# A change to a kernel

A Trainium2 kernel in raw Bass. Each change is traced through the code before it is run; then its result is given, and at the end why.

## The inputs

From the reference program:

~~~python
kernel_name = 'mk_hybrid_d1_jaxref_r4_32e7fc'
~~~

The reference program's inputs, by name, type and shape:

~~~text
L0_attn_a_x: float32 [4, 512, 512]
L0_attn_a_w_in: float32 [6144, 512]
L0_attn_a_w_out: float32 [512, 2048]
L0_attn_b_Wqa: float32 [512, 384]
L0_attn_b_Wqb: float32 [384, 2048]
L0_attn_b_Wkva: float32 [512, 192]
L0_attn_b_Wkvb: float32 [128, 3072]
L0_attn_b_Wo: float32 [2048, 512]
L0_ffn_gate_w: float32 [512, 8]
L0_ffn_w1: float32 [8, 512, 256]
L0_ffn_b1: float32 [8, 256]
L0_ffn_w2: float32 [8, 256, 512]
L0_ffn_b2: float32 [8, 512]
L0_ffn_shared_w1: float32 [512, 512]
L0_ffn_shared_b1: float32 [512]
L0_ffn_shared_w2: float32 [512, 512]
L0_ffn_shared_b2: float32 [512]
~~~

## The kernel

This version passes the check below. Parts that the changes do not touch are left out, as marked.

~~~python
from contextlib import ExitStack
import numpy as np
import concourse.bass as bass
from concourse import mybir
F32 = mybir.dt.float32
F32R = mybir.dt.float32r
BF16 = mybir.dt.bfloat16
I32 = mybir.dt.int32
U32 = mybir.dt.uint32
ALU = mybir.AluOpType
ACT = mybir.ActivationFunctionType
AX = mybir.AxisListType
P = 128
D = 512
KD = D // P
B = 4
S = 512
NT = S // P
H = 16
# ... lines 20 to 22 left out
KQ = 3
# ... lines 24 to 27 left out
TILES = B * S * 2 // P + E - 1
# ... lines 29 to 31 left out
STARTS = [0, 2 * NT, 3 * NT, TOKENS]
GROUPS = len(STARTS) - 1
GT = 2 * NT
WCOLS = 2 * (1024 + 1024)
SLOT = WCOLS + 264
HF = 256
KH = HF // P
# ... lines 39 to 42 left out
HI, LO = 0, 1
# ... lines 44 to 46 left out
S_AT = [0, 128, 384, 768]
S_COLS = 1280
def product(nc, out, hi, lo, mov_hi, mov_lo, first, last):
    nc.tensor.matmul(out, hi, mov_hi, start=first, stop=False)
    nc.tensor.matmul(out, hi, mov_lo, start=False, stop=False)
    return nc.tensor.matmul(out, lo, mov_hi, start=False, stop=last)
# ... lines 53 to 124 left out
    at = (slice(None), b, slice(None), slice(t * P, t * P + P))
# ... lines 126 to 141 left out
        last = nc.tensor.transpose(norm_bank(m, r, b, t)[:, k * P:k * P + P],
                                   normal_rows(m, r, b, t)[:, k * P:k * P + P], m.ident[:, :])
# ... lines 144 to 179 left out
def attend_tensor(nc, pe, m, a, mla, input_ready, first=nothing, after=nothing):
# ... lines 181 to 213 left out
    def output(v, slot, tiles):
        if tiles[0] == 0:
            pe.wait_ge(a.o_lo, v + 1)
        for t in tiles:
            ge(pe, a.y_added, NT * v + t - 1)
            at = slice(t * P, t * P + P)
            product(nc, m.bank[6 + t % 2][:, :], m.o[HI][:, at], m.o[LO][:, at],
                    m.wo[HI][:, slot, :], m.wo[LO][:, slot, :], True, True).then_inc(a.y_done, 1)
# ... lines 222 to 257 left out
    def project_v(s, h, b, half):
        pe.wait_ge(a.k_lo if half else a.q_lo, s + 1)
        for i in range(2):
            t = 2 * half + i
            for k in range(KD):
                if b == 0 and half == 0 and i == 0 and k % 2 == 0:
                    pe.wait_ge(a.vw_lo, h + 1 + k // 2)
                w_hi, w_lo = value_weights(m, k // 2)
# ... lines 266 to 270 left out
    def combine(s, h):
        pe.wait_ge(a.w_lo, parts * h + 3)
        pe.wait_ge(a.nope_out, s + 1)
        pe.wait_ge(a.rope_out, s + 1)
        product(nc, m.bank[3][:, :], m.w[HI][:, 576:576 + DH], m.w[LO][:, 576:576 + DH],
                m.w[HI][:, 1024:1536], m.w[LO][:, 1024:1536], True, True).then_inc(a.combined, 1)
    def step(h, odd, b, n1, n2, new=True, hook=nothing):
        s = 4 * h + b
        u, v = s - 1, s - 2
        bu, slot = (b - 1) % B, slot_of(*((h, odd) if b >= 2 else before(h, odd)))
        if mla and isinstance(h, int) and h == 0:
            input_ready(b)
        if n1:
            scores(u, bu)
        if not mla and isinstance(h, int) and h == 0:
            input_ready(b)
        if new and mla:
            project_q(s, h, odd, b)
        if n2:
            if b == 2:
                pe.wait_ge(a.wo_lo, h + 1)
            output(v, slot, (0, 1))
        if new and not mla:
            project_q(s, h, odd, b)
        hook(b, 0)
        if n1:
            turn(u)
        if new:
            project_k(s, h, odd, b)
            hook(b, 1)
            if not mla:
                if not odd:
                    project_v(s, h, b, 0)
                hook(b, 2)
            elif b == 0:
                combine(s, h)
        if n2 and mla:
            output(v, slot, (2, 3))
        if n1:
            times_v(u, *((h, odd) if b else before(h, odd)), bu)
        if n2 and not mla:
            output(v, slot, (2, 3))
        if new and not mla and not odd:
            project_v(s, h, b, 1)
        hook(b, 3)
# ... lines 316 to 321 left out
    step(H, 0, 0, True, True, new=False)
    after(1)
    step(H, 0, 1, False, True, new=False)
def split_weights(nc, act, m, a, mla, h, part, again, free=nothing):
# ... lines 326 to 342 left out
def attend_scalar(nc, act, m, a, mla, free, first=nothing, mid=nothing, after=nothing, prepare=nothing):
# ... lines 344 to 360 left out
    def exps(u, b):
        for t in range(NT):
            act.wait_ge(a.masked, NT * u + t + 1)
            at = m.s[:, S_AT[t]:S_AT[t] + (t + 1) * P]
            nc.scalar.activation(at, at, ACT.Exp, bias=m.top[:, b, t:t + 1], scale=-1.0,
                                 accum_out=m.rowsum[:, b, t:t + 1]).then_inc(a.probs_ready, 1)
# ... lines 367 to 370 left out
    def step(h, odd, b, n1, new=True, mid=None, hook=nothing):
# ... lines 372 to 441 left out
    def steps(h, odd):
        begins = isinstance(h, int) and h == 0
        for b in range(B):
            step(h, odd, b, b >= 1 or not begins, hook=first if begins else nothing,
                 mid=(lambda: mid(0)) if last_head(h) and b == B - 1 else None)
    over_heads(act, mla, steps)
    after(0)
    step(H, 0, 0, True, new=False, mid=lambda: mid(1))
    after(1)
def attend_vector(nc, dve, m, a, mla, first=nothing, mid=nothing, after=nothing):
# ... lines 452 to 459 left out
    def add_output(v, b, tiles):
        for t in tiles:
            dve.wait_ge(a.y_done, NT * v + t + 1)
            xt = m.x[:, b * NT + t, :]
            nc.vector.scalar_tensor_tensor(out=xt, in0=m.bank[6 + t % 2][:, :], scalar=m.inv[:, b, t:t + 1],
                                           in1=xt, op0=ALU.mult, op1=ALU.add).then_inc(a.y_added, 1)
# ... lines 466 to 470 left out
    def rest(out, bank, hi, done):
        return nc.vector.tensor_tensor(out, bank, hi.bitcast(F32), ALU.subtract).then_inc(done, 1)
    def step(h, odd, b, n1, n2, new=True, mid=None, hook=nothing):
        s = 4 * h + b
        u, v, bu, bv = s - 1, s - 2, (b - 1) % B, (b - 2) % B
# ... lines 476 to 498 left out
        if new:
            dve.wait_ge(a.k_hi, s + 1)
            if mla:
                rest(m.xT[LO][0:HALF, b, KQ, :], m.bank[4][0:HALF, :], m.xT[HI][0:HALF, b, KQ, :], a.k_lo)
                if b == 0:
                    dve.wait_ge(a.wo_hi, h + 1)
                    flat = m.bank[3][:, :].rearrange("p (a n) -> p a n", a=1)
# ... lines 506 to 515 left out
        if new and not mla and not odd:
            for half in range(2):
                dve.wait_ge(a.v_hi, pair_values(h, odd, b) - 2 + 2 * half)
                for other in range(2):
                    hi, lo = (values_part(part, half) for part in values_of(m, other, b))
                    rest(lo, values_bank(m, half, other), hi, a.v_lo)
        hook(b, 3)
    def steps(h, odd):
        begins = isinstance(h, int) and h == 0
        for b in range(B):
            step(h, odd, b, b >= 1 or not begins, b >= 2 or not begins, hook=first if begins else nothing,
                 mid=(lambda: mid(0)) if last_head(h) and b == B - 1 else None)
    over_heads(dve, mla, steps)
    after(0)
    step(H, 0, 0, True, True, new=False, mid=lambda: mid(1))
    after(1)
    step(H, 0, 1, False, True, new=False)
# ... lines 533 to 539 left out
    at = slice(dst[0], dst[1])
# ... lines 541 to 543 left out
def attend_gpsimd(nc, pool, m, a, mla, prepare=nothing):
    def rest_w(h, part):
        rest_weights(nc, pool, m, a, mla, h, part)
    def rest_vw(h):
        for part in range(2):
            pool.wait_ge(a.vw_hi, h + part + 1)
            hi, lo = value_weights(m, part)
# ... lines 551 to 553 left out
        at = one(odd)
        nc.gpsimd.tensor_tensor(m.wo[LO][:, at, :], m.wo_raw[:, 0:D].rearrange("p (a n) -> p a n", a=1),
                                m.wo[HI][:, at, :].bitcast(F32), ALU.subtract).then_inc(a.wo_lo, 1)
    def head(h, odd):
# ... lines 558 to 568 left out
        for b in range(B):
            s = 4 * h + b
            pool.wait_ge(a.rope_out, s + 1)
            ge(pool, a.q_lo, s)
            ge(pool, a.v_lo, s)
            if b == 0:
                pool.wait_ge(a.w_lo, 3 * (h + 1))
# ... lines 576 to 591 left out
def load_head(sp, m, a, w_dram, wo_dram, h):
    sp.dma_start(m.w_raw[:, 0:w_dram.shape[2]], w_dram[one(h), :, :].rearrange("h p n -> p (h n)")).then_inc(a.w_loaded, 16)
    sp.dma_start(m.wo_raw[:, 0:D], wo_dram[one(h), :, :].rearrange("h p n -> p (h n)")).then_inc(a.wo_loaded, 16)
def load_values(sp, m, a, wv_dram, pair):
    sp.dma_start(m.vw_raw, wv_dram[one(pair), :, :].rearrange("h p (a n) -> p (h a) n", a=2)).then_inc(a.vw_loaded, 16)
def attend_sync(nc, sp, m, a, mla, w_dram, wo_dram, wv_dram=None, prepare=nothing, after=nothing):
    def head(h, odd):
        if not (isinstance(h, int) and h == 0):
            sp.wait_ge(a.w_lo, a.parts * h)
            if not mla:
                sp.wait_ge(a.wo_lo, h)
# ... lines 603 to 619 left out
PAIRS = H // 2
PAIR_PARTS = ((0, 512), (896, 1536), (512, 896), (896, 1536))
def over_pairs(eng, steps):
    steps(0)
    with eng.Fori(1, PAIRS - 1) as p:
        steps(p)
    steps(PAIRS - 1)
def first_pair(p):
    return isinstance(p, int) and p == 0
def last_pair(p):
# ... lines 630 to 635 stand in the diff
        pe.wait_ge(a.k_lo, u + 1)
        for t in range(NT):
            out, n = scores_of(m, t)
            at = slice(t * P, t * P + P)
            product(nc, out, m.q[HI][:, at], m.q[LO][:, at], m.xT[HI][:, b, KQ, 0:n], m.xT[LO][:, b, KQ, 0:n],
                    True, True).then_inc(a.scores_done, 1)
    def turn(u):
        pe.wait_ge(a.probs_ready, NT * (u + 1))
        for group in ((0,), (1,), (3, 2)):
            col = 0
            for j in group:
                for t in range(j, NT):
                    last = nc.tensor.transpose(m.bank[min(j, 2)][:, col:col + P],
                                               m.s[:, S_AT[t] + j * P:S_AT[t] + j * P + P], m.ident[:, :])
                    col += P
            last.then_inc(a.pt_done, 1)
    def times_v(u, values):
        pe.wait_ge(a.v_lo, values)
        for j in range(NT):
            if j < 3:
                pe.wait_ge(a.pt_lo, 3 * u + j + 1)
            src, q0, n = PT_MOV[j]
            at = slice(j * DH, j * DH + DH)
# ... lines 659 to 681 stand in the diff
                           m.xT[HI][:, b, k, :], m.xT[LO][:, b, k, :], k == 0, k == KQ - 1)
        last.then_inc(a.proj_done, 1)
    def project_keys(s, b):
# ... lines 685 to 729 stand in the diff
    if part == 0:
        if first_pair(p):
            free(0)
        else:
            act.wait_ge(a.keys_done, 4 * p)
            act.wait_ge(a.proj_done, 8 * p - 1)
    if part == 1 and not first_pair(p):
        act.wait_ge(a.combined, 2 * p)
    if part == 2:
        ge(act, a.proj_done, 8 * p)
    if part == 3:
        act.wait_ge(a.wo_loaded, 16 * p + 16)
        act.wait_ge(a.combined, 2 * p + 1)
    at = slice(*PAIR_PARTS[part])
    nc.scalar.activation(m.w[HI][:, at], pair_raw(m, part), ACT.Copy).then_inc(a.w_hi, 1)
def rest_pair(nc, pool, m, a, p, part):
    pool.wait_ge(a.w_hi, 4 * p + part + 1)
    at = slice(*PAIR_PARTS[part])
    nc.gpsimd.tensor_tensor(m.w[LO][:, at], pair_raw(m, part), m.w[HI][:, at].bitcast(F32),
                            ALU.subtract).then_inc(a.w_lo, 1)
def mla_scalar(nc, act, m, a, free, mid=nothing, after=nothing):
    def exps(u, odd):
        for t in range(NT):
# ... lines 753 to 763 stand in the diff
        ahead = new and b == B - 1 and odd and not last_pair(p)
        if mid:
            mid()
        if n1:
            exps(u, 1 - odd)
        if new:
            act.wait_ge(a.proj_done, s + 1)
            nc.scalar.activation(m.qf[0:HALF, :], m.bank[3][0:HALF, :], ACT.Copy).then_inc(a.nope_out, 1)
            if ahead:
# ... lines 773 to 778 stand in the diff
            if odd:
                act.wait_ge(a.scores_done, NT * s)
            else:
                act.wait_ge(a.keys_done, 4 * p + b + 1)
            nc.scalar.activation(m.xT[HI][0:HALF, b, KQ, :], m.bank[4][HALF * odd:HALF * odd + HALF, :],
                                 ACT.Copy).then_inc(a.k_hi, 1)
# ... lines 785 to 806 stand in the diff
        for b in range(B):
            for odd in range(2):
                step(p, b, odd, b + odd > 0 or not first_pair(p),
                     mid=(lambda: mid(odd)) if last_pair(p) and b == B - 1 else None)
    over_pairs(act, steps)
    after(0)
    step(PAIRS, 0, 0, True, new=False)
    after(1)
# ... lines 815 to 831 stand in the diff
            nc.vector.tensor_tensor(m.pt_lo[:, dst:dst + n], m.bank[src][:, 0:n],
# ... lines 833 to 881 stand in the diff
            for odd in range(2):
                s = 8 * p + 2 * b + odd
# ... lines 884 to 891 stand in the diff
                if ahead:
                    pool.wait_ge(a.rope_added, s + 1)
                    rest_pair(nc, pool, m, a, p + 1, 0)
                if b == 0 and not odd and not first_pair(p):
                    pool.wait_ge(a.rope_added, s + 1)
                    rest_pair(nc, pool, m, a, p, 2)
# ... lines 898 to 911 stand in the diff
    sp.dma_start(m.wo_raw[:, 0:640], wo_dram[one(p), :, :].rearrange("h p n -> p (h n)")).then_inc(a.wo_loaded, 16)
def mla_sync(nc, sp, m, a, w_dram, wo_dram):
    def pair(p):
        if not first_pair(p):
            sp.wait_ge(a.w_lo, 4 * p)
            load_pair(sp, m, a, w_dram, wo_dram, p)
    over_pairs(sp, pair)
def prepare_sync(sp, m, wr, ws, xs_d):
    blank = m.blank.rearrange("p (r d) -> p r d", r=1).to_broadcast([P, BLOCKS // PIECES, ROW])
    blanks = [t.rearrange("(h r p) d -> h p r d", p=P, h=PIECES) for t in xs_d]
    def prepare(j):
# ... lines 923 to 926 left out
        sp.dma_start(m.raw, wr[one(j), :, :].rearrange("j p n -> p (j n)")).then_inc(m.raw_loaded, 16)
        for part in blanks:
            sp.dma_start(part[one(j), :, :, :].rearrange("h p r d -> (h p) r d"), blank).then_inc(m.filled, 16)
# ... lines 930 to 936 left out
def prepare_scalar(nc, act, m, small):
    def prepare(h, odd, part):
        act.wait_ge(m.raw_loaded, 8 * twice_piece(h, odd, part) + 16)
        nc.scalar.activation(m.prep_hi_t, m.raw, ACT.Copy).then_inc(m.prep_hi, 2)
        if isinstance(h, int) and h == 0 and part == 1:
            act.wait_ge(small, SMALL)
            nc.scalar.activation(m.gw[:, :, 0:E], m.gw_raw[:, :, :], ACT.Copy).then_inc(m.gw_split, 1)
# ... lines 944 to 960 left out
def one(i):
    return slice(i, i + 1) if isinstance(i, int) else bass.ds(i, 1)
def ge(eng, sem, value):
    if not isinstance(value, int) or value > 0:
        eng.wait_ge(sem, value)
# ... lines 966 to 1019 left out
def latent_vector(nc, dve, m, l, first, begin):
# ... lines 1021 to 1026 left out
    for b in range(B):
# ... lines 1028 to 1031 left out
        for c in range(KQ + 1):
            dve.wait_ge(l.hi, (KQ + 1) * b + c + 1)
            lo, hi = (m.xT[LO][:, b, c, :], m.xT[HI][:, b, c, :]) if c < KQ else (m.ckv[LO][:, b, :], m.ckv[HI][:, b, :])
# ... lines 1035 to 1076 left out
    bank, at = (7, 256) if b < 2 else (4, 0)
    at += (b % 2) * NT * 2 * E
    return m.bank[bank][:, at:at + NT * 2 * E]
def pick_vector(nc, dve, m, g, L, q):
    count = [CHAIN * (GROUPS * L + q)]
    then = chained(dve, g.chain, count)
    n, at = group(q)
    logits, pick1, pick2 = (t[:, 0:n, :] for t in (m.logits, m.pick1, m.pick2))
    def first_of_largest(top, pick, rank):
        then(nc.vector.tensor_reduce(top, logits, axis=AX.X, op=ALU.max))
        then(nc.vector.tensor_tensor(pick, logits, wide(top), ALU.is_equal))
        then(nc.vector.tensor_tensor(pick, pick, across(m.table[:, RAMP], n), ALU.mult))
        then(nc.vector.tensor_reduce(rank, pick, axis=AX.X, op=ALU.max))
        then(nc.vector.tensor_tensor(pick, pick, wide(rank), ALU.is_equal))
    dve.wait_ge(g.logits_done, B * L + STARTS[q + 1] // NT)
    bank, first = (7, 256) if q == 0 else (4, (q - 1) * NT * 2 * E)
# ... lines 1093 to 1098 left out
    then(nc.vector.scalar_tensor_tensor(out=logits, in0=pick1, scalar=-FLT_MAX,
                                        in1=logits, op0=ALU.mult, op1=ALU.add))
# ... lines 1101 to 1105 left out
    then = chained(dve, g.chain, count)
    dve.wait_ge(g.rank_done, GROUPS * L + q + 1)
    n, at = group(q)
# ... lines 1109 to 1120 left out
    then = chained(dve, g.gated, count)
# ... lines 1122 to 1129 left out
COUNT = slice(2 * E + 16, 2 * E + 16 + TILES)
# ... lines 1131 to 1135 left out
def tables_vector(nc, dve, m, rt, L):
    count = [TABLES * L]
    then = chained(dve, rt.tabled, count)
# ... lines 1139 to 1146 left out
    tiles = m.table[:, COUNT].rearrange("p (i a) -> p i a", a=1).to_broadcast([P, TILES, E - 1])
# ... lines 1148 to 1154 left out
    then(nc.vector.scalar_tensor_tensor(out=over[:, 1, :], in0=over[:, 0, :], scalar=float(CAP // P),
                                        in1=over[:, 1, :], op0=ALU.mult, op1=ALU.add))
# ... lines 1157 to 1164 left out
HQ_SLOT = [0, 1, 0, 1, 0, 0, 1, 0]
# ... lines 1166 to 1171 left out
def ring_count(ring, L, i):
    slot = i % ring
    uses = (TILES - slot + ring - 1) // ring
    return 16 * (uses * L + i // ring + 1)
def ffn_tensor(nc, pe, m, n, f, g, rt, a, L, tail=nothing):
# ... lines 1177 to 1191 left out
    def down(v, tiles, placed=0):
# ... lines 1193 to 1252 left out
    def input_for(i):
        pe.wait_ge(rt.xs_lo, i0 + i + 1)
        ge(pe, rt.biased, i0 + i - 1)
        if i < 2:
            pe.wait_ge(f.gelu_done, KH * (s0 + B + 1))
# ... lines 1258 to 1267 left out
    def shared_added(bank):
        pe.wait_ge(f.y_added, NT * (s0 + B) + Y_BANK.index(bank) + 1)
# ... lines 1270 to 1278 left out
    def route_down(i, slot, more=False):
# ... lines 1280 to 1284 left out
        for k in range(KH):
            at = slice(k * P, k * P + P)
            w = slot[:, 2048 + k * D:2048 + k * D + D]
            wl = slot[:, 3072 + k * D:3072 + k * D + D]
# ... lines 1289 to 1293 left out
            if more and k == KH - 1:
                input_for(i + 2)
            last = nc.tensor.matmul(out, h_lo, w, start=False, stop=k == KH - 1)
        last.then_inc(rt.y_done, 1)
        return expert
    ready(1)
    pe.wait_ge(m.gw_split, 2)
# ... lines 1301 to 1307 stand in the diff
    turn_logits(1)
    norm_tile(2, 0)
    up(1, 1, 0)
    norm_tile(2, 1)
    norm_tile(2, 2)
# ... lines 1313 to 1320 left out
    pe.wait_ge(f.gelu_done, KH * (s0 + 2))
# ... lines 1322 to 1346 left out
    before, slot, coming = None, slot_for(expert_of(0)), None
    for i in range(TILES):
# ... lines 1349 to 1360 left out
        before, slot = slot, coming
# ... lines 1362 to 1377 left out
def ffn_scalar(nc, act, m, n, f, g, rt, a, L, xs_d, root=nothing, tail=nothing):
    r, s0 = 2 * L + 1, 2 * B * L
    i0 = TILES * L
    def hidden(v, j):
        s, slot = s0 + v, HQ_SLOT[v]
        act.wait_ge(f.up_done, KH * s + j + 1)
# ... lines 1384 to 1386 left out
        nc.scalar.activation(m.hid[:, j, :], m.bank[j][:, :], ACT.Gelu,
                             bias=m.b1[:, v // B, j:j + 1]).then_inc(f.gelu_done, 1)
        act.wait_ge(f.gelu_done, KH * s + j + 1)
        if j == 0 and HQ_BEFORE[v] is not None:
            act.wait_ge(f.y_done, NT * (s0 + HQ_BEFORE[v] + 1))
# ... lines 1392 to 1394 left out
        nc.scalar.activation(m.hq[HI][:, slot, j, :], m.hid[:, j, :], ACT.Copy).then_inc(f.h_hi, 1)
    def norm_tile(b, t):
        norm_tile_scalar(nc, act, m, n, r, b, t)
    def logits(b):
        act.wait_ge(g.lt_done, B * L + b + 1)
        ge(act, g.logits_done, B * L + b - 1)
        nc.scalar.activation(m.lt[b % 2], m.bank[3][0:2 * E, :], ACT.Copy).then_inc(g.lt_out, 1)
    def tag(q):
        act.wait_ge(g.chain, CHAIN * (GROUPS * L + q) + RANKED)
        n, at = group(q)
        first = STARTS[q] % GT
        nc.scalar.activation(m.rows[q > 0][:, first:first + n, D:ROW], m.meta[:, at, :], ACT.Copy).then_inc(g.tagged, 1)
    def input_hi(i):
        act.wait_ge(rt.turned, i0 + i + 1)
        ge(act, rt.up_done, i0 + i - 1)
        nc.scalar.activation(m.xsT[HI][i % 2], m.bank[T_BANK[i % 2]][:, :], ACT.Copy).then_inc(rt.xs_hi, 1)
# ... lines 1411 to 1417 left out
        nc.scalar.activation(m.hs[:, i % 2, :], m.hs[:, i % 2, :], ACT.Gelu).then_inc(rt.gelu_done, 1)
    def hidden_hi(i):
        act.wait_ge(rt.h_turned, i0 + i + 1)
        ge(act, rt.y_done, i0 + i - 1)
        nc.scalar.activation(m.hT[HI][:, i % 2, :], m.bank[H_BANK[i % 2]][:, 0:HF], ACT.Copy).then_inc(rt.h_hi, 1)
    logits(0)
# ... lines 1424 to 1433 stand in the diff
    tag(0)
    hidden(1, 1)
    norm_tile(2, 3)
    logits(2)
    norm_tile(3, 0)
# ... lines 1439 to 1450 left out
    act.wait_ge(f.h_lo, KH * (s0 + B + 1))
    act.wait_ge(f.y_done, NT * (s0 + B))
# ... lines 1453 to 1456 left out
    for i in range(TILES):
# ... lines 1458 to 1462 left out
        if i == 3:
            act.wait_ge(g.gated, 4 * L + 1)
            nc.scalar.activation(m.gap_exp[:, :], m.gap[:, :], ACT.Exp).then_inc(g.exp_done, 1)
# ... lines 1466 to 1473 left out
def ffn_vector(nc, dve, m, n, f, g, rt, a, L, stats=nothing, start=nothing, tail=nothing):
    r, s0 = 2 * L + 1, 2 * B * L
    i0 = TILES * L
    def rest(v, j):
        slot = HQ_SLOT[v]
        dve.wait_ge(f.h_hi, KH * (s0 + v) + j + 1)
        nc.vector.tensor_tensor(m.hq[LO][:, slot, j, :], m.hid[:, j, :], m.hq[HI][:, slot, j, :].bitcast(F32),
                                ALU.subtract).then_inc(f.h_lo, 1)
    def add(v, tiles=range(NT)):
# ... lines 1483 to 1485 left out
        for t in tiles:
            dve.wait_ge(f.y_done, NT * (s0 + v) + t + 1)
            xt = m.x[:, b * NT + t, :]
            nc.vector.tensor_tensor(xt, m.bank[Y_BANK[t]][:, :], xt, ALU.add).then_inc(f.y_added, 1)
# ... lines 1490 to 1495 left out
    def mark(i):
        rows = m.xs[i % RING]
        nc.vector.tensor_scalar(m.first[:, i % 2:i % 2 + 1], rows[:, D + 1:D + 2], m.esc[:, i:i + 1], -float(B * S),
                                ALU.is_equal, ALU.mult).then_inc(rt.marked, 1)
# ... lines 1500 to 1507 left out
    def bias(i, expert):
# ... lines 1509 to 1513 left out
    def output(i, expert):
        dve.wait_ge(rt.y_done, i0 + i + 1)
        if i >= Y_RING:
            dve.wait_ge(rt.y_stored[i % Y_RING], ring_count(Y_RING, L, i - Y_RING))
        nc.vector.tensor_tensor(m.yb[i % Y_RING], m.bank[OUT_BANK[i % 2]][:, :],
                                m.b2[:, bass.ds(expert % 2, 1), :].rearrange("p a n -> p (a n)"),
                                ALU.add).then_inc(rt.y_out, 1)
# ... lines 1521 to 1565 left out
    before = None
# ... lines 1567 to 1579 left out
        before = expert
# ... lines 1581 to 1604 left out
def combine_vector(nc, dve, m, rt, L, b):
    dve.wait_ge(rt.ys_in[b], YS_LOADS[b] * (L + 1))
    for t in range(NT):
        i = NT * b + t
        c = TOKENS * L + i
        xt = m.x[:, i, :]
# ... lines 1611 to 1624 left out
def sum_gpsimd(nc, pool, m, rt, L, b):
    for t in range(NT):
        c = (TOKENS - NT) * L + NT * (b - 1) + t
        pool.wait_ge(rt.scaled, 2 * c + 2)
        first, second = (m.ys[L][b][k][t] for k in range(2))
        nc.gpsimd.tensor_tensor(first, first, second, ALU.add).then_inc(rt.summed, 1)
    pool.wait_ge(rt.summed, (TOKENS - NT) * L + NT * b)
def gather_vector(nc, dve, m, f, rt, L, b):
    dve.wait_ge(f.y_added, NT * (2 * B * L + B + b + 1))
    for t in range(NT):
        dve.wait_ge(rt.summed, (TOKENS - NT) * L + NT * (b - 1) + t + 1)
        xt = m.x[:, NT * b + t, :]
# ... lines 1637 to 1640 left out
def ffn_gpsimd(nc, pool, m, n, f, g, rt, a, L, xs_d, ys_d):
    r = 2 * L + 1
    i0 = TILES * L
    def restage(i):
# ... lines 1645 to 1647 left out
        nc.gpsimd.tensor_scalar(m.rows[0][:, i, 0:D], m.x[:, i, :], m.moments[:, b, t, 0:1], m.rstd[:, b, t:t + 1],
                                ALU.subtract, ALU.mult).then_inc(rt.restaged, 1)
    def scatter(i):
# ... lines 1651 to 1656 left out
        half = i // GT
        for k in range(2):
            nc.gpsimd.indirect_dma_start(xs_d, bass.IndirectOffsetOnAxis(ap=m.pos[:, k, i:i + 1], axis=0),
                                         m.rows[half][:, i % GT, :], None).then_inc(rt.scattered[half], 16)
# ... lines 1661 to 1665 left out
    pool.wait_ge(a.av_done, B * H)
# ... lines 1667 to 1682 left out
def ffn_sync(nc, sp, m, n, f, g, rt, a, L, ws, b1r, bs, xs_d, ys_d, between=nothing, after=nothing):
# ... lines 1684 to 1691 left out
    def load_bias(e):
        sp.dma_start(m.b1s[:, e % 2, WCOLS:WCOLS + HF], b1r[e:e + 1, :].to_broadcast([P, HF])).then_inc(rt.w_ready, 16)
        sp.dma_start(m.b2[:, e % 2, :], bs[e:e + 1, :].to_broadcast([P, D])).then_inc(rt.w_ready, 16)
# ... lines 1695 to 1698 left out
    def load_output(b):
        rows = ys_d[0:2 * B * S, :].rearrange("(k b p t) d -> k b p t d", k=2, b=B, t=NT)
        for k in range(2):
            for dst, tiles in m.ys_parts[L][b][k]:
                sp.dma_start(dst, rows[k, b, :, tiles, :]).then_inc(rt.ys_in[b], 16)
    sp.wait_ge(m.prep_stored, 32 * PIECES)
    sp.wait_ge(a.w_lo, 2 * H)
    sp.wait_ge(a.wo_lo, H)
# ... lines 1707 to 1713 stand in the diff
    sp.wait_ge(m.bias_stored, 16)
    if L:
        sp.wait_ge(rt.w_ready, 64 * E)
    sp.wait_ge(rt.scattered[0], 32 * GT * (L + 1))
    load_slot(0)
    sp.wait_ge(rt.tables_out, TABLES_OUT * (L + 1))
    sp.wait_ge(rt.scattered[1], 32 * GT * (L + 1))
    for i in range(RING):
        if i == 2:
            sp.wait_ge(f.up_done, KH * (s0 + B + 1))
# ... lines 1724 to 1728 left out
    sp.wait_ge(f.y_done, NT * (s0 + B))
    between()
    for e in range(2, E):
# ... lines 1732 to 1735 left out
        sp.wait_ge(rt.y_done, end + i0)
# ... lines 1737 to 1743 left out
    if L == 0:
        sp.wait_ge(f.up_done, KH * (s0 + 2 * B))
        after()
        sp.wait_ge(f.y_done, NT * (s0 + 2 * B))
# ... lines 1748 to 1759 left out
class AttendSems:
    def __init__(self, sem, mla):
# ... lines 1762 to 1764 left out
        self.w_lo = sem("w_lo")
        self.wo_hi = sem("wo_hi")
        self.wo_lo = sem("wo_lo")
# ... lines 1768 to 1774 left out
        self.scores_done = sem("scores_done")
        self.masked = sem("masked")
        self.probs_ready = sem("probs_ready")
        self.inverted = sem("inverted")
        self.pt_done = sem("pt_done")
        self.pt_hi = sem("pt_hi")
        self.pt_lo = sem("pt_lo")
        self.av_done = sem("av_done")
        self.o_hi = sem("o_hi")
        self.o_lo = sem("o_lo")
# ... lines 1785 to 1790 stand in the diff
            self.combined = sem("combined")
# ... lines 1792 to 1797 stand in the diff
            self.vw_hi = sem("vw_hi")
            self.vw_lo = sem("vw_lo")
class LatentSems:
    def __init__(self, sem):
        self.w_in = sem("w_in")
        self.done = sem("done")
        self.hi = sem("hi")
        self.lo = sem("lo")
# ... lines 1806 to 1808 left out
        self.rope_out = sem("rope_out")
# ... lines 1810 to 1812 left out
class GateSems:
    def __init__(self, sem):
# ... lines 1815 to 1822 left out
        self.exp_done = sem("exp_done")
class RouteSems:
    def __init__(self, sem):
# ... lines 1826 to 1841 left out
        self.y_done = sem("y_done")
# ... lines 1843 to 1847 left out
        self.combined = sem("combined")
class ExpertSems:
    def __init__(self, sem):
# ... lines 1851 to 1858 left out
        self.y_done = sem("y_done")
        self.y_added = sem("y_added")
class Buffers:
    pass
def program(nc, x_in, wa, wva, woa, wb, wob, rope, gate, b1, wr, b1r, b2r, b2s, table, out):
    with ExitStack() as ctx:
        def sb(name, shape, dt=F32):
            return ctx.enter_context(nc.sbuf_tensor(name, shape, dt))
# ... lines 1867 to 1870 left out
        def plain(name, shape):
            places[name] = (nc.sbuf_base + 31) // 32 * 32
            return sb(name, shape)
        def full(name, of, cols, dt=F32):
            return nc.alloc_sbuf_tensor_at(name, [P, cols.stop - cols.start], dt, offset=places[of] + 4 * cols.start)
# ... lines 1876 to 1887 left out
        m.wo = pair("wo", [P, 2, D])
# ... lines 1889 to 1900 left out
        m.rowsum = sb("rowsum", [P, B, NT])
        m.inv = sb("inv", [P, B, NT])
        m.stats = sb("stats", [P, B, NT, 6])
        m.moments = sb("moments", [P, B, NT, 2])
        m.var, m.root, m.rstd0, m.rstd = (sb(n, [P, B, NT]) for n in ("var", "root", "rstd0", "rstd"))
        m.newt = sb("newt", [P, B, 3, NT])
        arena = rounded("arena", [P, 2 * SLOT])
        m.slots = arena[:, :].rearrange("p (s n) -> p s n", s=2)
        m.b1s = full("b1s", "arena", slice(0, 2 * SLOT))[:, :].rearrange("p (s n) -> p s n", s=2)
        m.ckv = [arena[:, i * B * S:(i + 1) * B * S].rearrange("p (b n) -> p b n", b=B) for i in range(2)]
        m.raw_lo, m.prep_hi_t = arena[:, 6144:7168], arena[:, 7168:8192]
        m.ckv32 = m.s[:, 0:S]
        m.ctok = full("ctok", "arena", slice(4096, 6144))[:, :].rearrange("p (b n) -> p b n", b=B)
        m.raw = full("raw", "arena", slice(6144, 7168))[:, :]
        m.rope = m.raw.rearrange("p (b n) -> p b n", b=2)
        m.qf, m.ra, m.rb = (full(n, "arena", slice(7168 + i * S, 7168 + (i + 1) * S))[:, :] for i, n in enumerate(("qf", "ra", "rb")))
        m.blank = full("blank", "arena", slice(8192, 8192 + ROW))[:, :]
# ... lines 1918 to 1927 stand in the diff
        m.rows = [full(f"rows{i}", "arena", slice(i * SLOT, i * SLOT + GT * ROW))[:, :].rearrange("p (t n) -> p t n", t=GT)
                  for i in range(2)]
        m.meta = sb("meta", [P, TOKENS, ROW - D])
        m.xs = singles + [t[:, k * ROW:(k + 1) * ROW] for t in doubles for k in range(2)]
        m.yb = [full("yb0", "hq_hi", slice(1536, 2048))[:, :], full("yb1", "hq_lo", slice(1536, 2048))[:, :], m.w_raw[:, 1024:1536]]
        flat = [t[:, :, :, :].rearrange("p a k n -> p (a k n)") for t in m.hq]
        turned = full("xs_turned", "xn", slice(0, 1024), F32R)
        m.xsT = [[turned[:, 0:512], turned[:, 512:1024]], [t[:, 1024:1536] for t in m.w]]
        m.wob_flat = [full("w2b_hi", "wo_raw", slice(0, 1024), F32R), full("w2b_lo", "w_raw", slice(0, 1024), F32R)]
        m.wob = [t[:, :].rearrange("p (k n) -> p k n", k=KH) for t in m.wob_flat]
        arrived = [full(f"arrived{i}", "arena", slice(i * SLOT, i * SLOT + 4096))[:, :].rearrange("p (k t n) -> p k t n", k=2, t=NT)
                   for i in range(2)]
        late = [[full(f"arrived_{name}", name, slice(0, 2048))[:, :].rearrange("p (t n) -> p t n", t=NT) for name in names]
                for names in (("hq_hi", "hq_lo"), ("xT_hi", "xT_lo"))]
        def parts_of(k):
            return [(doubles[k][:, 0:D].rearrange("p (t n) -> p t n", t=1), slice(0, 1)),
# ... lines 1944 to 1963 left out
        m.esc, m.first, m.ids = sb("esc", [P, TILES]), sb("first", [P, 2]), sb("ids", [P, IDS], U32)
# ... lines 1965 to 1969 left out
        m.bank = [ctx.enter_context(nc.psum_tensor(f"bank{i}", [P, 512], F32)) for i in range(8)]
# ... lines 1971 to 1987 left out
        def _(sp):
# ... lines 1989 to 2006 left out
            def load_wkva():
                first = slice(512, 1024)
# ... lines 2009 to 2053 left out
        def woven_first(stats, start, tile):
            def first(b, i):
# ... lines 2056 to 2066 left out
        def woven(collect, stats, start, tile):
            def first(b, i):
# ... lines 2069 to 2081 left out
        def _(act):
# ... lines 2083 to 2086 left out
            def tiles(r):
# ... lines 2088 to 2099 left out
        def _(dve):
            def stats(r):
                def measured(b):
                    if r == 0 and b:
                        dve.wait_ge(x_loaded[b], 16)
                    norm_stats_vector(nc, dve, m, n, r, b, x0_loaded if r == b == 0 else None)
# ... lines 2106 to 2108 left out
            def both(r):
                def begun(b):
# ... lines 2111 to 2115 left out
            def tiles(r):
# ... lines 2117 to 2165 left out
def kernel(**inputs):
# ... lines 2167 to 2170 left out
    def tiles(w, cols):
# ... lines 2172 to 2218 left out
~~~

## The check

Each version is built for the chip and then run in the instruction-level simulator with its race detector on. The run must end, and the outputs must be finite and agree with the reference within bounds. A version can fail by a data race, a semaphore race, a deadlock, NaN or inf, wrong values, a read of memory that it has not written, or a refusal by the build. The simulator fills memory that was never written with NaN and refuses most reads of bytes that still belong to an earlier tile.

## Change 1, to the kernel above

~~~diff
--- before.py
+++ after.py
@@ -630,6 +630,8 @@
     return isinstance(p, int) and p == PAIRS - 1
 def pair_raw(m, part):
     return m.wo_raw[:, 0:640] if part == 3 else m.w_raw[:, PAIR_PARTS[part][0]:PAIR_PARTS[part][1]]
+def pair_out(w):
+    return 2 * (w % 2)
 def mla_tensor(nc, pe, m, a, input_ready, after=nothing):
     def scores(u, b):
         pe.wait_ge(a.q_lo, u + 1)
@@ -659,23 +661,23 @@
             last = product(nc, m.bank[5][:, q0:q0 + n], m.v[HI][:, at], m.v[LO][:, at],
                            m.pt_hi[:, src:src + n], m.pt_lo[:, src:src + n], j == 0, j == NT - 1)
         last.then_inc(a.av_done, 1)
-    def output(v, odd, tiles):
-        if tiles[0] == 0:
-            pe.wait_ge(a.o_lo, v + 1)
-        for t in tiles:
-            ge(pe, a.y_added, NT * v + t - 1)
-            at = slice(t * P, t * P + P)
-            product(nc, m.bank[6 + t % 2][:, :], m.o[HI][:, at], m.o[LO][:, at],
-                    m.wo[HI][:, odd, :], m.wo[LO][:, odd, :], True, True).then_inc(a.y_done, 1)
+    def output(w, bw, t, p):
+        if t == 0:
+            pe.wait_ge(a.o_lo, 2 * w + 2)
+            if bw == 0:
+                pe.wait_ge(a.wo_lo, 2 * p + 2)
+        ge(pe, a.y_added, NT * w + t - 1)
+        at = slice(t * P, t * P + P)
+        for odd in range(2):
+            hi, lo = m.os[pair_out(bw) + odd]
+            last = product(nc, m.bank[6 + t % 2][:, :], hi[:, at], lo[:, at],
+                           m.wo[HI][:, odd, :], m.wo[LO][:, odd, :], odd == 0, odd == 1)
+        last.then_inc(a.y_done, 1)
     def project_q(s, p, b, odd):
         if b == 0:
             pe.wait_ge(a.w_lo, 4 * p + (3 if odd else 1))
         ge(pe, a.nope_out, s)
         ge(pe, a.rope_out, s)
-        if b == 0 and odd:
-            pe.wait_ge(a.wo_lo, 2 * p + 1)
-        if b == 1 and not odd:
-            pe.wait_ge(a.wo_lo, 2 * p + 2)
         for k in range(KQ):
             at = slice(P + (KQ * odd + k) * DH, P + (KQ * odd + k + 1) * DH)
             last = product(nc, m.bank[3][:, :], m.w[HI][:, at], m.w[LO][:, at],
@@ -685,45 +687,50 @@
         ge(pe, a.k_lo, s)
         product(nc, m.bank[4][:, :], m.w[HI][:, 0:P], m.w[LO][:, 0:P],
                 m.ckv[HI][:, b, :], m.ckv[LO][:, b, :], True, True).then_inc(a.keys_done, 1)
-    def combine(s, p, odd):
+    def combine(p, odd):
         pe.wait_ge(a.w_lo, 4 * p + (4 if odd else 2))
-        pe.wait_ge(a.nope_out, s + 1)
-        pe.wait_ge(a.rope_out, s + 1)
-        product(nc, m.bank[3][:, :], m.w[HI][:, 896:1024], m.w[LO][:, 896:1024],
+        ge(pe, a.y_added, 4 * NT * p - 1 + odd)
+        product(nc, m.bank[6 + odd][:, :], m.w[HI][:, 896:1024], m.w[LO][:, 896:1024],
                 m.w[HI][:, 1024:1536], m.w[LO][:, 1024:1536], True, True).then_inc(a.combined, 1)
     def step(p, b, odd, n1, n2, new=True):
         s = 8 * p + 2 * b + odd
-        u, v = s - 1, s - 2
+        u = s - 1
         bu = b if odd else (b - 1) % B
+        w, bw, first = (4 * p + b - 1, (b - 1) % B, 0) if odd else (4 * p + b - 2, (b - 2) % B, 2)
+        joins = new and b == 1
         if first_pair(p) and not odd:
             input_ready(b)
         if n1:
             scores(u, bu)
         if new:
             project_q(s, p, b, odd)
-        if n2:
-            if b == 1:
-                pe.wait_ge(a.wo_lo, 2 * p + odd + 1)
-            output(v, odd, (0, 1))
+        if joins and odd:
+            combine(p, 1)
+        if n2 and not (joins and odd):
+            output(w, bw, first, p)
+        if new and not odd:
+            project_keys(s, b)
         if n1:
             turn(u)
-        if new and not odd:
-            project_keys(s, b)
-        if new and b == 0:
-            combine(s, p, odd)
+        if n2 and joins and odd:
+            output(w, bw, first, p)
         if n2:
-            output(v, odd, (2, 3))
+            output(w, bw, first + 1, p)
+        if joins and not odd:
+            combine(p, 0)
         if n1:
             times_v(u, 4 * p + b + odd)
     def steps(p):
         for b in range(B):
             for odd in range(2):
-                step(p, b, odd, b + odd > 0 or not first_pair(p), b > 0 or not first_pair(p))
+                begun = not first_pair(p)
+                step(p, b, odd, b + odd > 0 or begun, b >= (1 if odd else 2) or begun)
     over_pairs(pe, steps)
     after(0)
     step(PAIRS, 0, 0, True, True, new=False)
     after(1)
-    step(PAIRS, 0, 1, False, True, new=False)
+    for t in range(NT):
+        output(B * PAIRS - 1, B - 1, t, PAIRS - 1)
 def split_pair(nc, act, m, a, p, part, free=nothing):
     if part < 2:
         act.wait_ge(a.w_loaded, 16 * p + 16)
@@ -753,11 +760,24 @@
             act.wait_ge(a.masked, NT * u + t + 1)
             at = m.s[:, S_AT[t]:S_AT[t] + (t + 1) * P]
             nc.scalar.activation(at, at, ACT.Exp, bias=m.top[:, odd, t:t + 1], scale=-1.0,
-                                 accum_out=m.rowsum[:, odd, t:t + 1]).then_inc(a.probs_ready, 1)
+                                 accum_out=m.rowsum[:, odd, t:t + 1]).then_inc(a.exp_done, 1)
+        for t in range(NT):
+            if t % 2 == 0:
+                act.wait_ge(a.inverted, 2 * u + t // 2 + 1)
+            at = m.s[:, S_AT[t]:S_AT[t] + (t + 1) * P]
+            nc.scalar.activation(at, at, ACT.Copy, scale=m.inv[:, odd, t:t + 1]).then_inc(a.probs_ready, 1)
     def probs_hi(u):
         for g, (dst, n, src) in enumerate(((0, 512, 0), (512, 384, 1), (1024, 384, 2))):
             act.wait_ge(a.pt_done, 3 * u + g + 1)
             nc.scalar.activation(m.pt_hi[:, dst:dst + n], m.bank[src][:, 0:n], ACT.Copy).then_inc(a.pt_hi, 1)
+    def joined(p, odd):
+        act.wait_ge(a.combined, 2 * p + odd + 1)
+        if first_pair(p):
+            free(1)
+        else:
+            act.wait_ge(a.y_done, 4 * NT * p)
+        nc.scalar.activation(m.wo[HI][:, one(odd), :], m.bank[6 + odd][:, :].rearrange("p (a n) -> p a n", a=1),
+                             ACT.Copy).then_inc(a.wo_hi, 1)
     def step(p, b, odd, n1, new=True, mid=None):
         s = 8 * p + 2 * b + odd
         u = s - 1
@@ -773,6 +793,8 @@
                 split_pair(nc, act, m, a, p + 1, 0)
             if b == 0 and not odd and not first_pair(p):
                 split_pair(nc, act, m, a, p, 2)
+            if b == 1 and odd:
+                joined(p, 1)
         if n1:
             probs_hi(u)
         if new:
@@ -785,22 +807,16 @@
             act.wait_ge(a.nope_out, s + 1)
             act.wait_ge(a.rope_added, s + 1)
             nc.scalar.activation(m.q[HI][:, :], m.qf[:, :], ACT.Copy).then_inc(a.q_hi, 1)
-            if b == 0:
-                act.wait_ge(a.combined, 2 * p + odd + 1)
-                if first_pair(p):
-                    free(1)
-                else:
-                    act.wait_ge(a.y_done, 32 * p + 4 * odd - 4)
-                nc.scalar.activation(m.wo[HI][:, one(odd), :], m.bank[3][:, :].rearrange("p (a n) -> p a n", a=1),
-                                     ACT.Copy).then_inc(a.wo_hi, 1)
-                if not odd:
-                    split_pair(nc, act, m, a, p, 3)
+            if b == 1 and not odd:
+                joined(p, 0)
+                split_pair(nc, act, m, a, p, 3)
             if ahead:
                 split_pair(nc, act, m, a, p + 1, 1)
         if n1:
             act.wait_ge(a.av_done, u + 1)
-            ge(act, a.y_done, 4 * u)
-            nc.scalar.activation(m.o[HI][:, :], m.bank[5][:, :], ACT.Copy).then_inc(a.o_hi, 1)
+            w, slot = (4 * p + b, 0) if odd else (4 * p + b - 1, 1)
+            ge(act, a.y_done, NT * (w - 1))
+            nc.scalar.activation(m.os[pair_out(b if odd else (b - 1) % B) + slot][HI], m.bank[5][:, :], ACT.Copy).then_inc(a.o_hi, 1)
         if new and not odd:
             nc.scalar.activation(m.v[HI][:, :], m.ctok[:, b, :], ACT.Copy).then_inc(a.v_hi, 1)
     def steps(p):
@@ -815,17 +831,23 @@
 def mla_vector(nc, dve, m, a, mid=nothing, late=nothing, after=nothing):
     def mask_and_max(u, odd):
         for t in range(NT):
+            if t % 2 == 0:
+                dve.wait_ge(a.scores_done, NT * u + t + 2)
+                nc.vector.memset(m.tick[:, t // 2:t // 2 + 1], 0.0)
             out, _ = scores_of(m, t)
             n = (t + 1) * P
             nc.vector.tensor_tensor_reduce(
                 out=m.s[:, S_AT[t]:S_AT[t] + n], in0=out[:, 0:n], in1=m.mask[:, S - n:S], scale=-SCALE,
                 scalar=FLT_MAX, op0=ALU.add, op1=ALU.min, accum_out=m.top[:, odd, t:t + 1]).then_inc(a.masked, 1)
-    def add_output(v, b, odd, tiles):
-        for t in tiles:
-            dve.wait_ge(a.y_done, NT * v + t + 1)
-            xt = m.x[:, b * NT + t, :]
-            nc.vector.scalar_tensor_tensor(out=xt, in0=m.bank[6 + t % 2][:, :], scalar=m.inv[:, odd, t:t + 1],
-                                           in1=xt, op0=ALU.mult, op1=ALU.add).then_inc(a.y_added, 1)
+    def invert(u, odd):
+        for half in range(2):
+            dve.wait_ge(a.exp_done, NT * u + 2 * half + 2)
+            at = (slice(None), odd, slice(2 * half, 2 * half + 2))
+            nc.vector.reciprocal(m.inv[at], m.rowsum[at]).then_inc(a.inverted, 1)
+    def add_output(w, bw, t):
+        dve.wait_ge(a.y_done, NT * w + t + 1)
+        xt = m.x[:, bw * NT + t, :]
+        nc.vector.tensor_tensor(xt, m.bank[6 + t % 2][:, :], xt, ALU.add).then_inc(a.y_added, 1)
     def probs_lo(u):
         for g, (dst, n, src) in enumerate(((0, 512, 0), (512, 384, 1), (1024, 384, 2))):
             dve.wait_ge(a.pt_hi, 3 * u + g + 1)
@@ -833,49 +855,55 @@
                                     m.pt_hi[:, dst:dst + n].bitcast(F32), ALU.subtract).then_inc(a.pt_lo, 1)
     def rest(out, bank, hi, done):
         return nc.vector.tensor_tensor(out, bank, hi.bitcast(F32), ALU.subtract).then_inc(done, 1)
+    def join(p, odd):
+        dve.wait_ge(a.wo_hi, 2 * p + odd + 1)
+        flat = m.bank[6 + odd][:, :].rearrange("p (a n) -> p a n", a=1)
+        rest(m.wo[LO][:, one(odd), :], flat, m.wo[HI][:, one(odd), :], a.wo_lo)
     def step(p, b, odd, n1, n2, new=True, mid=None):
         s = 8 * p + 2 * b + odd
-        u, v, bv = s - 1, s - 2, (b - 1) % B
+        u = s - 1
+        w, bw, first = (4 * p + b - 1, (b - 1) % B, 0) if odd else (4 * p + b - 2, (b - 2) % B, 2)
         if mid:
-            dve.wait_ge(a.y_added, NT * (s - 2))
             mid()
         if n1:
-            dve.wait_ge(a.scores_done, NT * (u + 1))
-        if n2:
-            nc.vector.reciprocal(m.inv[:, odd, :], m.rowsum[:, odd, :]).then_inc(a.inverted, 1)
-        if n1:
             mask_and_max(u, 1 - odd)
+            invert(u, 1 - odd)
         if new:
             dve.wait_ge(a.proj_done, s + 1)
             ge(dve, a.rope_added, s)
             rotate(nc, m, m.bank[3]).then_inc(a.rope_out, 1)
+        if new and b == 1 and odd:
+            join(p, 1)
         if n2:
-            dve.wait_ge(a.inverted, v + 1)
-            add_output(v, bv, odd, (0, 1))
+            add_output(w, bw, first)
         if n1:
             probs_lo(u)
         if new:
             dve.wait_ge(a.k_hi, s + 1)
             rest(m.xT[LO][0:HALF, b, KQ, :], m.bank[4][HALF * odd:HALF * odd + HALF, :], m.xT[HI][0:HALF, b, KQ, :], a.k_lo)
         if n2:
-            add_output(v, bv, odd, (2, 3))
-        if new and b == 0:
-            dve.wait_ge(a.wo_hi, 2 * p + odd + 1)
-            flat = m.bank[3][:, :].rearrange("p (a n) -> p a n", a=1)
-            rest(m.wo[LO][:, one(odd), :], flat, m.wo[HI][:, one(odd), :], a.wo_lo)
+            add_output(w, bw, first + 1)
+        if new and b == 1 and not odd:
+            join(p, 0)
         if n1:
             dve.wait_ge(a.o_hi, u + 1)
-            rest(m.o[LO][:, :], m.bank[5][:, :], m.o[HI][:, :], a.o_lo)
+            hi, lo = m.os[pair_out(b if odd else (b - 1) % B) + (0 if odd else 1)]
+            rest(lo, m.bank[5][:, :], hi, a.o_lo)
+    def measured(p, odd):
+        dve.wait_ge(a.y_added, NT * (4 * p + odd + 1))
+        mid(odd)
     def steps(p):
         for b in range(B):
             for odd in range(2):
-                step(p, b, odd, b + odd > 0 or not first_pair(p), b > 0 or not first_pair(p),
-                     mid=(lambda: mid(odd)) if last_pair(p) and b == B - 1 else None)
+                begun = not first_pair(p)
+                step(p, b, odd, b + odd > 0 or begun, b >= (1 if odd else 2) or begun,
+                     mid=(lambda: measured(p, odd)) if last_pair(p) and b == B - 1 else None)
     over_pairs(dve, steps)
     after(0)
     step(PAIRS, 0, 0, True, True, new=False, mid=late)
     after(1)
-    step(PAIRS, 0, 1, False, True, new=False)
+    for t in range(NT):
+        add_output(B * PAIRS - 1, B - 1, t)
 def mla_gpsimd(nc, pool, m, a):
     def steps(p):
         for b in range(B):
@@ -884,8 +912,6 @@
                 pool.wait_ge(a.rope_out, s + 1)
                 ge(pool, a.q_lo, s)
                 ge(pool, a.v_lo, 4 * p + b + odd)
-                if b == 0:
-                    pool.wait_ge(a.w_lo, 4 * p + (4 if odd else 2))
                 nc.gpsimd.tensor_tensor(m.qf[HALF:P, :], m.ra[HALF:P, :], m.rb[HALF:P, :],
                                         ALU.add).then_inc(a.rope_added, 1)
                 ahead = b == B - 1 and odd and not last_pair(p)
@@ -898,14 +924,14 @@
                 pool.wait_ge(a.q_hi, s + 1)
                 nc.gpsimd.tensor_tensor(m.q[LO][:, :], m.qf[:, :], m.q[HI][:, :].bitcast(F32),
                                         ALU.subtract).then_inc(a.q_lo, 1)
-                if b == 0 and not odd:
-                    rest_pair(nc, pool, m, a, p, 3)
                 if ahead:
                     rest_pair(nc, pool, m, a, p + 1, 1)
                 if not odd:
                     pool.wait_ge(a.v_hi, 4 * p + b + 1)
                     nc.gpsimd.tensor_tensor(m.v[LO][:, :], m.ctok[:, b, :], m.v[HI][:, :].bitcast(F32),
                                             ALU.subtract).then_inc(a.v_lo, 1)
+                if b == 1 and not odd:
+                    rest_pair(nc, pool, m, a, p, 3)
     over_pairs(pool, steps)
 def load_pair(sp, m, a, w_dram, wo_dram, p):
     sp.dma_start(m.w_raw[:, :], w_dram[one(p), :, :].rearrange("h p n -> p (h n)")).then_inc(a.w_loaded, 16)
@@ -1301,7 +1327,7 @@
     pe.wait_ge(m.count_set, COUNT_SET)
     logits(0)
     up(0, 0, 0)
-    pe.wait_ge(a.y_added, NT * B * H)
+    pe.wait_ge(a.y_added, a.outputs)
     turn_logits(0)
     logits(1)
     up(0, 0, 1)
@@ -1424,10 +1450,12 @@
     norm_root_scalar(nc, act, m, n, r, 2)
     hidden(0, 0)
     logits(1)
+    if L:
+        act.wait_ge(a.y_done, a.outputs - NT)
     hidden(0, 1)
     norm_root_scalar(nc, act, m, n, r, 3)
     norm_tile(2, 0)
-    act.wait_ge(a.y_done, NT * B * H)
+    act.wait_ge(a.y_done, a.outputs)
     hidden(1, 0)
     norm_tile(2, 1)
     norm_tile(2, 2)
@@ -1707,7 +1735,7 @@
     load_split(sp, ws, 2 * E + 3, whole, [t[:, :] for t in m.wob_flat], f.w2b_in)
     sp.wait_ge(a.proj_done, a.projections * B * H)
     load_split(sp, ws, 2 * E, whole, [t[:, 0:1024] for t in m.w], f.w1_in)
-    sp.wait_ge(a.y_done, NT * B * H)
+    sp.wait_ge(a.y_done, a.outputs)
     load_split(sp, ws, 2 * E + 1, whole, m.wo1, f.w2_in)
     sp.wait_ge(a.av_done, B * H)
     load_split(sp, ws, 2 * E + 2, whole, (m.pt_hi[:, 0:1024], m.pt_lo[:, 0:1024]), f.w1b_in)
@@ -1785,6 +1813,7 @@
         self.y_done = sem("y_done")
         self.y_added = sem("y_added")
         self.projections = 1 if mla else 2
+        self.outputs = NT * B * (PAIRS if mla else H)
         self.parts = 2
         if mla:
             self.keys_done = sem("keys_done")
@@ -1792,6 +1821,7 @@
             self.nope_out = sem("nope_out")
             self.rope_out = sem("rope_out")
             self.rope_added = sem("rope_added")
+            self.exp_done = sem("exp_done")
         else:
             self.v_done = sem("v_done")
             self.vw_loaded = sem("vw_loaded")
@@ -1918,10 +1948,12 @@
         m.gw_raw = sb("gw_raw", [P, KD, E])
         m.gw = sb("gw", [P, KD, 2 * E], F32R)
         m.b1 = sb("b1", [P, SHARED, KH])
-        m.bias = sb("bias", [P, KH])
-        m.b2 = sb("b2", [P, 2, D])
+        m.tick = sb("tick", [P, 2])
+        m.b2 = plain("b2", [P, 2, D])
         m.vw_raw = m.ctok[:, 2:4, :]
         m.vw2 = pair("vw2", [P, ROW])
+        spare_out = [full(f"pair_out_{n}", "b2", slice(i * D, (i + 1) * D), F32R)[:, :] for i, n in enumerate(("hi", "lo"))]
+        m.os = [m.o, m.k, [t[:, 0:D] for t in m.vw2], spare_out]
         m.lt = [m.w_raw[0:2 * E, 1024:1536], m.xn[0:2 * E, 0, :]]
         singles = [full(f"row_{name}", name, slice(0, ROW))[:, :] for name in ("vw2_hi", "vw2_lo")]
         doubles = [full(f"row_{name}", name, slice(0, 2 * ROW))[:, :] for name in ("pt_hi", "pt_lo")]
~~~

### Trace

1. Hunks in order.
- `pair_out(w)` returns `2 * (w % 2)`, an index into `m.os`.
- PE `output`: one tile per call, two heads summed in `bank[6 + t % 2]`; `o_lo`, `wo_lo`, `y_added`, `y_done`.
- `project_q` loses two `wo_lo` waits.
- `combine` moves from `bank[3]` to `bank[6 + odd]` and to b=1; the PE step is reordered.
- ACT `exps`: `exp_done`, then a Copy scaled by `m.inv`. New `joined`. `o_hi` writes `m.os`.
- DVE: `tick` memset, `invert`, `add_output` without `inv`, `join`, `measured`.
- Pool: the `w_lo` wait at b=0 is removed; part 3 moves to b=1.
- FFN waits use `a.outputs`; one new ACT wait.
- SBUF: `bias` removed, `tick` added, `b2` made `plain`, `m.os` aliases `o`, `k`, `vw2`, `b2`.

2. Counts. NT=4, B=4, PAIRS=8, `outputs` = 4·4·8 = 128 for mla. Odd steps emit tiles 0,1 of w=4p+b-1, even steps tiles 2,3 of w=4p+b-2. First trips: s=3 gives w=0 tiles 0,1, s=4 gives w=0 tiles 2,3. Last: (7,3,1) gives w=30 tiles 0,1, `step(PAIRS,0,0)` w=30 tiles 2,3, the tail loop w=31. Total 128. `measured` waits 4·29=116 and 120; w=28 finishes at (7,2,1)/(7,3,0)? Tiles 2,3 of w=28 belong to b=2 even of... w=4p+b-2=28 means p=7, b=2, so 116 is reached before (7,3,0); w=29 finishes at (7,3,0), giving 120 before (7,3,1). Both are reachable.

3. `o_lo` wait. w covers steps s=2w and 2w+1; the DVE increments `o_lo` to u+1. `output(w=0,t=0)` at s=3 wants 2, produced in DVE step 2 for u=1. Slots: step 1 (odd, b=0) writes `os[0]`, step 2 (even, b=1) writes `os[pair_out(0)+1]`=`os[1]`; the PE reads `os[0+odd]`. Written before read. Overwrite: `os[0]` is rewritten at step 5 (w=2) after `y_done >= NT*(w-1)` = 4, all tiles of w=0. The LO write follows `o_hi`. Closed by that `ge`.

4. `wo_lo` with `bw == 0`. At (p,1,1), `2p+2` needs `join(p,0)` and `join(p,1)`. At (p,0,1), bw=3. The tail call has bw=3. `combine(p,1)` is issued before this `output`; ACT `joined(p,1)` sits after `nope_out`, DVE `join(p,1)` after `rotate`; `turn(u)` precedes the output but needs only `exps`. No cycle.

5. Do `combine` writes collide with banks 6/7? `combine(p,0)` at (p,1,0) writes bank 6 after `y_added >= 16p-1`. Bank 6's last user is tile 2 of w=4p-1, increment number 16p-1. `combine(p,1)` writes bank 7 after 16p, tile 3. Both close. For p=0 both waits vanish; earlier users of banks 6/7 are in lines left out. Next writes: `output(t=0)` to bank 6 and `t=1` to bank 7 come after `wo_lo >= 2p+2`, so both joins have read their banks. ACT and DVE reads of one bank are ordered by `wo_hi`.

6. `m.wo` overwrite. `joined` waits `y_done >= 16p`, every output of pair p-1, whose last tiles issue at (p,1,0) ahead of `combine(p,0)`. Satisfiable and sufficient.

7. Weight columns 896:1536. Part 1 written at `ahead`, waiting `combined >= 2p` for the new pair: both combines of the earlier pair. Part 3 waits `combined >= 2p+1`. `w_lo` order on Pool per pair: part 0, 1 (ahead), 2 at (p,0,0), 3 at (p,1,0), so counts 4p+1..4p+4 still match. For p=0, parts 0 to 2 are in lines left out. Pool's `rest_pair(p,3)` waits `w_hi >= 4p+4`: ACT step (p,1,0) needs `q_hi` earlier, then `joined(p,0)` needs `combine(p,0)`, which precedes `times_v` and needs `add_output` tile 2, after `probs_lo`. On ACT `probs_hi` and `k_hi` precede `joined`. No cycle. The LO half of part 3 is written after `w_hi`, hence after `combine(p,0)`. `mla_sync` waits `w_lo >= 4p`, covering `wo_raw`.

8. Removed Pool wait `w_lo` at b=0, ahead of the `m.qf[HALF:P]` write. Its operands `qf`, `ra`, `rb` are arena columns 7168:8704, not `w`; the write is guarded by `q_lo >= s`. Removed `project_q` `wo_lo` waits guarded `bank[3]` against `combine` readers; `combine` no longer uses bank 3.

9. Softmax chain. Exp then Copy on `m.s`, same engine: Copy t=0,1 waits `inverted >= 2u+1`, which needs `exp_done >= 4u+2`; t=2,3 likewise. `inverted` now counts two per u, matching. `reciprocal` rewriting `inv[odd]` at u+2 follows `exp_done` of u+2, whose scores follow `turn(u)` and `probs_ready`. `rowsum[odd]` at u+2 is ordered the same way after `inverted`. `mask` for u+1 writing `m.s`: scores(u+1) issue after `turn(u)`; the Trainium skill, "TensorE: Matmul & The Clock Gate", states matmuls finish in program order. `top[odd]` closes through that chain as well.

10. Finer `scores_done` waits. The DVE reads tiles 0,1 at `4u+2` while the PE writes tiles 2,3. Is a bank shared between the pairs? `scores_of` is left out; nothing printed places them. The new `memset` of `tick[:,0]` at u+1 follows that at u on DVE with waits between (`exp_done` depends on later DVE `masked`), so the writes are ordered by completion of a later FIFO instruction; nobody reads `tick`.

11. `project_keys` moved before `turn(u)`. It writes `bank[4]` after `k_lo >= s`, the last reader of bank 4 being the DVE `rest` of step s-1, which follows `k_hi`. DVE step s-1 reaches it without PE step s. `turn` uses banks 0 to 2. Closed.

12. Removed DVE wait `y_added >= NT*(s-2)` before `mid`. For `late` at `step(PAIRS,0,0)` the old wait was 4·62=248, covering batch 2's last adds. Now `mid=late` runs with no wait. Batch 2 of the last pair is w=30: tiles 0,1 added at (7,3,1), tiles 2,3 added later in this very step. If `late` measures batch 2 it reads unfinished `x`. What `late` does is in lines left out. In the old code 248 covered v≤61 = batch 2 odd head, like `mid(0)` at s=62 (240, v≤59, batch 1 done) and `mid(1)` at s=63 (244). So the old waits were generic: `mid(0)` had batch 1 complete, `mid(1)` only half of batch 2. `mid(odd)` therefore needs at most batch 0/1, consistent with `measured`. FFN lines `norm_root_scalar(r, 2)` show batch 2's root taken later. Open, not decidable.

13. Aliases. `os[1]`=`m.k`, `os[2]`=`vw2`, `os[3]`=`b2` bytes (2·512 floats, fits). `os[3]` holds bw=1,3, read until `y_done`=128. `load_bias` DMA into `m.b2`: SP passes `y_done >= a.outputs` before `load_slot(0)`. `os[2]` (w=30) is free at 124, matching the new `y_done >= outputs - NT`. `m.xs` rows over `vw2` load after the same SP wait. Earlier `b2` reads by layer 0's FFN precede through `x`. Remaining uses of `m.bias` are not printed.

14. Operands. ACT Copy with pointer scale in fp32 SBUF; `add_output` has one PSUM input; accumulation `start` only at odd=0, whole bank. Normalising before transposition is arithmetically equal.

15. Weighing. No printed line produces a fault. The riskiest accesses are `combine` into banks 6/7, closed by `ge(pe, a.y_added, 4 * NT * p - 1 + odd)` and the `wo_lo` wait, then the unguarded `late` and the score banks, both resting on unseen lines. A pass is expected, with a data race the likeliest alternative.

Verdict before the run: it passes the check (chance of passing: 62 in 100).

### Result

The version failed with a data race.

~~~text
RaceCondition: Serialization hazard (Pool instruction with Q7 core 4 reading SBUF partitions 64-79 then Pool instruction with Q7 core 0 reading SBUF partitions 64-79): the earlier instruction is Pool instruction #227 and engine Pool is only synchronized with Pool instructions through #226 when the current instruction issues; two Q7 cores both reading, or both writing, the same 16 SBUF partitions at the same time can corrupt data and hang the Pool engine (seen on trn2 hardware). Make the Pool engine wait for the earlier instruction's completion before it issues the current one.
Earlier instruction:
I-1326 :  PL TensorTensor wait:S[mla_w_hi]>=4 out=[dt.float32r@w_lo_set+896:[[1536, 128], [1, 640]]] in=[dt.float32@wo_raw_set:[[1024, 128], [1, 640]], dt.float32@w_hi_set+896:[[1536, 128], [1, 640]]] op=AluOpType.subtract  update:S[mla_w_lo]++1
Current instruction:
I-1330 :  PL TensorTensor wait:S[mla_v_lo]>=2 out=[dt.float32@qf_52_set+32768:[[512, 64], [1, 512]]] in=[dt.float32@ra_53_set+32768:[[512, 64], [1, 512]], dt.float32@rb_54_set+32768:[[512, 64], [1, 512]]] op=AluOpType.add  update:S[mla_rope_added]++1
~~~

## Trying a fix

The message pairs Pool #227, the `rest_pair` of part 3 (`w_lo` from column 896, waiting `mla_w_hi` >= 4), with the next rope add, which waits `mla_v_lo` >= 2: step (0,1,1). The add starts at partition 64, so its core 0 reads partitions 64-79, as core 4 of #227 does. Part 3 now comes after the `v_lo` subtraction, so the add's waits reach only #226. The change deleted the Pool wait on `w_lo`. Its even half is missed too: part 1 of pair p+1 ends (p,3,1), and the add at (p+1,0,0) needs only part 0 through `project_q`. A repair must order both adds behind `w_lo`: 4p+2 at (p,0,0), and 4p+4, moved along with part 3, at (p,1,1).

~~~diff
--- before.py
+++ after.py
@@ -913,4 +913,6 @@
                 ge(pool, a.q_lo, s)
                 ge(pool, a.v_lo, 4 * p + b + odd)
+                if b == odd:
+                    pool.wait_ge(a.w_lo, 4 * p + (4 if odd else 2))
                 nc.gpsimd.tensor_tensor(m.qf[HALF:P, :], m.ra[HALF:P, :], m.rb[HALF:P, :],
                                         ALU.add).then_inc(a.rope_added, 1)
~~~

`b == odd` selects only (p,0,0) and (p,1,1), where, (0,0,0) apart, the last Pool instruction is part 1 or part 3; counts 4p+2 and 4p+4 are exactly those increments. Both instructions are already issued, and their `w_hi` needs nothing from the waiting add, so no deadlock arises. Later `w_lo` increments follow the waits on Pool. What remains is a fault hidden so far: the unguarded `late`, the score banks or the aliases over left-out lines. A pass is more likely than not. Chance of passing: 70 in 100.

The patched version passed the check.

The run confirms that with both waits no race is reported; the patched version was not run on a chip. The wait at (1,1) cures the reported pair and gives up only that overlap. The wait at (0,0) was not tested alone. "the last Pool instruction is part 1 or part 3" leaves out (0,0,0): parts 0 to 2 of the first pair lie in left-out lines.

## Why change 1 failed

The rule that decides the case: two Pool instructions in which different Q7 cores both read, or both write, the same 16 partitions need a completion wait or an explicit drain between them.

The Trainium skill, "GPSIMD Engine Reference", agrees that consecutive Pool instructions are no barrier between cores. On trn2 such a meeting has been seen to corrupt data and hang the engine; whether the cores meet depends on timing.

Before the change, the `v_lo` subtract followed part 3, so the next add's wait on `v_lo` already covered part 3, and the deleted wait on `w_lo` held that add as well.

The trace in hindsight. Step 8 visited the removed wait and dismissed it: "Its operands `qf`, `ra`, `rb` are arena columns 7168:8704, not `w`". It assumed a wait on `w_lo` could only guard data in `w`. A wait unrelated to the operands called for another purpose: in the printed MLA lines Pool alone increments `w_lo`, `q_lo` and `v_lo`, so these waits hold the half-partition add behind the preceding Pool instruction. Step 7 placed part 3 at (p,1,0) but checked only overwrites, counts and cycles; listing the Pool queue would have shown what comes next.

Step 7 also misplaces a line: it puts the add of tile 2 "after `probs_lo`", but on even steps `add_output(w, bw, first)` adds tile 2 before `probs_lo(u)` and only tile 3 is added after it. Its finding of no cycle still stands.

One line of step 13 is false: "`os[2]` (w=30) is free at 124". For w=30, bw=2 and `pair_out(2)` is 0, so 124 frees `m.o` and `m.k`; `os[2]` serves w=31 until 128.

Step 15's "No printed line produces a fault" is false: part 3 in its new place and the add that follows it are both printed.

Step 12 left open whether `late` needs the removed wait. That stays open in the patched version: the lines of `late` are left out, and the simulator reported nothing.

To carry over. When a change moves a GpSimd instruction or removes a Pool wait, list the Pool queue in order. Where two instructions start at different partitions, so that different cores both read, or both write, the same 16 partitions, check that a completion wait or an explicit drain stands between them, whichever comes first and even when they share no tensor.
